# Shorter start and tail of the DLRM tower: split id load, reordered last tile, last pair chunk loaded from another queue, last first-layer pass reordered by chunk

A Trainium2 kernel in raw Bass, reviewed for correctness before it was run.

## The reference

~~~python
import numpy as np
import jax
import jax.numpy as jnp
def _softmax(x, axis=-1):
    return jax.nn.softmax(x, axis=axis)
def _gelu(x):
    return jax.nn.gelu(x, approximate=True)
def _silu(x):
    return jax.nn.silu(x)
def _sigmoid(x):
    return jax.nn.sigmoid(x)
def _layernorm(x, axis=-1, eps=1e-05):
    m = jnp.mean(x, axis=axis, keepdims=True)
    v = jnp.var(x, axis=axis, keepdims=True)
    return (x - m) / jnp.sqrt(v + eps)
def _scatter_add(tgt, idx, src, axis=0):
    return tgt.at[idx].add(src)
def _segment_sum(src, seg, n):
    return jax.ops.segment_sum(src, seg, n)
kernel_name = 'mk_dlrm_tower_d1_rec_r8_45c507'
def setup_inputs(seed: int=0):
    np.random.seed(seed)
    _w = jnp.asarray
    def _rec_inputs():
        import jax
        import jax.numpy as jnp
        _tk = jax.random.key(seed)
        ids = jnp.stack([jax.random.randint(jax.random.fold_in(_tk, 200 + f), (2048,), 0, v, jnp.int32) for f, v in enumerate([1250, 1000, 12500, 125000, 1000, 12500, 1000, 1000, 1250, 12500, 1000, 1000, 1000, 1000, 12500, 1000, 12500, 1250, 12500, 1000, 12500, 12500, 12500, 1250, 1000, 1000])], axis=1)
        tbl_0 = 0.05 * jax.random.normal(jax.random.fold_in(_tk, 500 + 0), (1250, 128), jnp.float32)
        tbl_1 = 0.05 * jax.random.normal(jax.random.fold_in(_tk, 500 + 1), (1000, 128), jnp.float32)
        tbl_2 = 0.05 * jax.random.normal(jax.random.fold_in(_tk, 500 + 2), (12500, 128), jnp.float32)
        tbl_3 = 0.05 * jax.random.normal(jax.random.fold_in(_tk, 500 + 3), (125000, 128), jnp.float32)
        tbl_4 = 0.05 * jax.random.normal(jax.random.fold_in(_tk, 500 + 4), (1000, 128), jnp.float32)
        tbl_5 = 0.05 * jax.random.normal(jax.random.fold_in(_tk, 500 + 5), (12500, 128), jnp.float32)
        tbl_6 = 0.05 * jax.random.normal(jax.random.fold_in(_tk, 500 + 6), (1000, 128), jnp.float32)
        tbl_7 = 0.05 * jax.random.normal(jax.random.fold_in(_tk, 500 + 7), (1000, 128), jnp.float32)
        tbl_8 = 0.05 * jax.random.normal(jax.random.fold_in(_tk, 500 + 8), (1250, 128), jnp.float32)
        tbl_9 = 0.05 * jax.random.normal(jax.random.fold_in(_tk, 500 + 9), (12500, 128), jnp.float32)
        tbl_10 = 0.05 * jax.random.normal(jax.random.fold_in(_tk, 500 + 10), (1000, 128), jnp.float32)
        tbl_11 = 0.05 * jax.random.normal(jax.random.fold_in(_tk, 500 + 11), (1000, 128), jnp.float32)
        tbl_12 = 0.05 * jax.random.normal(jax.random.fold_in(_tk, 500 + 12), (1000, 128), jnp.float32)
        tbl_13 = 0.05 * jax.random.normal(jax.random.fold_in(_tk, 500 + 13), (1000, 128), jnp.float32)
        tbl_14 = 0.05 * jax.random.normal(jax.random.fold_in(_tk, 500 + 14), (12500, 128), jnp.float32)
        tbl_15 = 0.05 * jax.random.normal(jax.random.fold_in(_tk, 500 + 15), (1000, 128), jnp.float32)
        tbl_16 = 0.05 * jax.random.normal(jax.random.fold_in(_tk, 500 + 16), (12500, 128), jnp.float32)
        tbl_17 = 0.05 * jax.random.normal(jax.random.fold_in(_tk, 500 + 17), (1250, 128), jnp.float32)
        tbl_18 = 0.05 * jax.random.normal(jax.random.fold_in(_tk, 500 + 18), (12500, 128), jnp.float32)
        tbl_19 = 0.05 * jax.random.normal(jax.random.fold_in(_tk, 500 + 19), (1000, 128), jnp.float32)
        tbl_20 = 0.05 * jax.random.normal(jax.random.fold_in(_tk, 500 + 20), (12500, 128), jnp.float32)
        tbl_21 = 0.05 * jax.random.normal(jax.random.fold_in(_tk, 500 + 21), (12500, 128), jnp.float32)
        tbl_22 = 0.05 * jax.random.normal(jax.random.fold_in(_tk, 500 + 22), (12500, 128), jnp.float32)
        tbl_23 = 0.05 * jax.random.normal(jax.random.fold_in(_tk, 500 + 23), (1250, 128), jnp.float32)
        tbl_24 = 0.05 * jax.random.normal(jax.random.fold_in(_tk, 500 + 24), (1000, 128), jnp.float32)
        tbl_25 = 0.05 * jax.random.normal(jax.random.fold_in(_tk, 500 + 25), (1000, 128), jnp.float32)
        _rk = jax.random.fold_in(_tk, 7)
        r_dense_features = -0.000520686 + 1.00062 * jax.random.normal(jax.random.fold_in(_rk, 101), (2048, 128), jnp.float32)
        W_top1 = 0.0405887 * jax.random.normal(jax.random.fold_in(_tk, 801), (607, 512), jnp.float32)
        W_top2 = 0.0441942 * jax.random.normal(jax.random.fold_in(_tk, 802), (512, 256), jnp.float32)
        W_top3 = 0.0625 * jax.random.normal(jax.random.fold_in(_tk, 803), (256, 1), jnp.float32)
        b_top1 = jnp.zeros((512,), jnp.float32)
        b_top2 = jnp.zeros((256,), jnp.float32)
        return (r_dense_features, ids, tbl_0, tbl_1, tbl_2, tbl_3, tbl_4, tbl_5, tbl_6, tbl_7, tbl_8, tbl_9, tbl_10, tbl_11, tbl_12, tbl_13, tbl_14, tbl_15, tbl_16, tbl_17, tbl_18, tbl_19, tbl_20, tbl_21, tbl_22, tbl_23, tbl_24, tbl_25, W_top1, b_top1, W_top2, b_top2, W_top3)
    r_dense_features, ids, tbl_0, tbl_1, tbl_2, tbl_3, tbl_4, tbl_5, tbl_6, tbl_7, tbl_8, tbl_9, tbl_10, tbl_11, tbl_12, tbl_13, tbl_14, tbl_15, tbl_16, tbl_17, tbl_18, tbl_19, tbl_20, tbl_21, tbl_22, tbl_23, tbl_24, tbl_25, W_top1, b_top1, W_top2, b_top2, W_top3 = _rec_inputs()
    def _L0_rec_setup():
        import jax, jax.numpy as jnp
        import numpy as np
        NUM_SPARSE = 26
        EMBED_DIM = 128
        BATCH = 2048
        key = jax.random.key(seed)
        k1, k2 = jax.random.split(key)
        dense_features = jax.random.normal(k1, (BATCH, EMBED_DIM), dtype=jnp.float32)
        sparse_features = jax.random.normal(k2, (BATCH, NUM_SPARSE, EMBED_DIM), dtype=jnp.float32)
        return {'dense_features': dense_features, 'sparse_features': sparse_features}
    _L0_rec_all = _L0_rec_setup()
    _L0_rec_in = {k: v for k, v in _L0_rec_all.items() if k in ()}
    del _L0_rec_all
    return {'r_dense_features': r_dense_features, 'ids': ids, 'tbl_0': tbl_0, 'tbl_1': tbl_1, 'tbl_2': tbl_2, 'tbl_3': tbl_3, 'tbl_4': tbl_4, 'tbl_5': tbl_5, 'tbl_6': tbl_6, 'tbl_7': tbl_7, 'tbl_8': tbl_8, 'tbl_9': tbl_9, 'tbl_10': tbl_10, 'tbl_11': tbl_11, 'tbl_12': tbl_12, 'tbl_13': tbl_13, 'tbl_14': tbl_14, 'tbl_15': tbl_15, 'tbl_16': tbl_16, 'tbl_17': tbl_17, 'tbl_18': tbl_18, 'tbl_19': tbl_19, 'tbl_20': tbl_20, 'tbl_21': tbl_21, 'tbl_22': tbl_22, 'tbl_23': tbl_23, 'tbl_24': tbl_24, 'tbl_25': tbl_25, 'W_top1': W_top1, 'b_top1': b_top1, 'W_top2': W_top2, 'b_top2': b_top2, 'W_top3': W_top3}
def reference(r_dense_features, ids, tbl_0, tbl_1, tbl_2, tbl_3, tbl_4, tbl_5, tbl_6, tbl_7, tbl_8, tbl_9, tbl_10, tbl_11, tbl_12, tbl_13, tbl_14, tbl_15, tbl_16, tbl_17, tbl_18, tbl_19, tbl_20, tbl_21, tbl_22, tbl_23, tbl_24, tbl_25, W_top1, b_top1, W_top2, b_top2, W_top3):
    import jax
    import jax.numpy as jnp
    def _L0_rec_ref(dense_features, sparse_features):
        import jax, jax.numpy as jnp
        import numpy as np
        NUM_SPARSE = 26
        EMBED_DIM = 128
        BATCH = 2048
        F = NUM_SPARSE + 1
        combined = jnp.concatenate([dense_features[:, None, :], sparse_features], axis=1)
        interactions = jnp.einsum('bfd,bgd->bfg', combined, combined)
        iu, ju = jnp.triu_indices(F, k=1)
        interactions_flat = interactions[:, iu, ju]
        return jnp.concatenate([dense_features, interactions_flat], axis=1)
    e = jnp.stack([tbl_0[ids[:, 0]], tbl_1[ids[:, 1]], tbl_2[ids[:, 2]], tbl_3[ids[:, 3]], tbl_4[ids[:, 4]], tbl_5[ids[:, 5]], tbl_6[ids[:, 6]], tbl_7[ids[:, 7]], tbl_8[ids[:, 8]], tbl_9[ids[:, 9]], tbl_10[ids[:, 10]], tbl_11[ids[:, 11]], tbl_12[ids[:, 12]], tbl_13[ids[:, 13]], tbl_14[ids[:, 14]], tbl_15[ids[:, 15]], tbl_16[ids[:, 16]], tbl_17[ids[:, 17]], tbl_18[ids[:, 18]], tbl_19[ids[:, 19]], tbl_20[ids[:, 20]], tbl_21[ids[:, 21]], tbl_22[ids[:, 22]], tbl_23[ids[:, 23]], tbl_24[ids[:, 24]], tbl_25[ids[:, 25]]], axis=1)
    z = _L0_rec_ref(r_dense_features, e)
    z = z.reshape(z.shape[0], -1)
    h = jnp.concatenate([z, r_dense_features], axis=1)
    h = jnp.maximum(h @ W_top1 + b_top1, 0.0)
    h = jnp.maximum(h @ W_top2 + b_top2, 0.0)
    y = h @ W_top3
    return y
_drawn_inputs = setup_inputs
def setup_inputs(seed=0):
    import zlib
    import numpy as np
    out = dict(_drawn_inputs(seed))
    spreads = {'b_top1': (0.0, 0.1), 'b_top2': (0.0, 0.1)}
    factors = {}
    for name, (base, spread) in spreads.items():
        noise = np.random.default_rng([zlib.crc32(name.encode()), seed]).standard_normal(out[name].shape)
        drawn = base * np.exp(spread * noise) if base else spread * noise
        out[name] = jnp.asarray(drawn.astype(out[name].dtype))
    for name, factor in factors.items():
        out[name] = (out[name] * factor).astype(out[name].dtype)
    return out
~~~

## The kernel before

This version passed the check below.

~~~python
from concourse import mybir
import concourse.bass as bass
F32 = mybir.dt.float32
F32R = mybir.dt.float32r
I32 = mybir.dt.int32
ALU = mybir.AluOpType
ACT = mybir.ActivationFunctionType
P = 128
BATCH = 2048
D = 128
TABLES = 26
F = TABLES + 1
SUBS = 2
TILE = SUBS * P
TILES = BATCH // TILE
HIDDEN1, HIDDEN2 = 512, 256
N1, N2 = HIDDEN1 // P, HIDDEN2 // P
ONEHOT = [1, 4, 6, 7, 10, 11, 12, 13, 15]
GATHERED = [n for n in range(TABLES) if n not in ONEHOT]
NO, NG = len(ONEHOT), len(GATHERED)
ROWS = 1000
KC = 8
KR = ROWS // KC
UNIT = 2
PER_TABLE = KC // UNIT
UNITS = PER_TABLE * NO
RING = 9
assert UNITS % RING == 0
SPRAY = KR // 16 * 16
ORDER = [0] + [1 + n for n in GATHERED] + [1 + n for n in ONEHOT]
DENSE = 0
GROUP = 4
GROUPS = [(a, min(a + GROUP, NG)) for a in range(0, NG, GROUP)]
GT = SUBS * len(GROUPS)
ALONE = NO - len(GROUPS)
QUAD = 32
QUADS = P // QUAD
BANK_I = 16
SUBW = P * F + QUAD - F
LAYER2_AFTER = (1, 2)
PART = 8
PARTS = QUAD // PART
assert PARTS == N1 == 4 and PARTS <= len(GROUPS)
SHIFTS = F // 2
PAIRS = SHIFTS * F
ZC = -(-PAIRS // P)
ZROWS = [min(P, PAIRS - c * P) for c in range(ZC)]
WIDE = F + SHIFTS
BANKS_G = QUAD // BANK_I
GRAMS = SUBS * BANKS_G
RUN = SUBS * QUAD
def z_loads():
    out = []
    for s in range(1, SHIFTS + 1):
        p = 0
        while p < F:
            q = (s - 1) * F + p
            n = min(F - p, P - q % P)
            out.append((s, p, n, q // P, q % P))
            p += n
    return out
Z_LOADS = z_loads()
Z_OF = [sum(load[3] == c for load in Z_LOADS) for c in range(ZC)]
def tower(nc, dense, ids_rows, ids_flat, tables, w1, w2, b1, b2_and_w3, y):
    from contextlib import ExitStack
    ctx = ExitStack()
    with ctx:
        def sb(name, shape, dt=F32):
            return ctx.enter_context(nc.sbuf_tensor(name, shape, dt))
        def ps(name, shape):
            return ctx.enter_context(nc.psum_tensor(name, shape, F32))
        def sem(name):
            return ctx.enter_context(nc.semaphore(name))
        ident = sb("ident", [P, P])
        ids_sb = sb("ids_sb", [P, BATCH // P, NG], I32)
        ids_now = sb("ids_now", [P, SUBS, NG], I32)
        rowid = sb("rowid", [P, KC])
        ids_oh = sb("ids_oh", [P, NO, TILE], I32)
        onehot = sb("onehot", [P, RING, UNIT, TILE], F32R)
        tab_hi = sb("tab_hi", [P, NO, KC, D], F32R)
        tab_lo = sb("tab_lo", [P, NO, KC, D], F32R)
        shared = sb("shared", [P, 2 * KC * D])
        raw = shared[:, :].rearrange("p (n r) -> p n r", n=2)
        h1 = shared[:, 0:N1 * TILE].rearrange("p (n b) -> p n b", n=N1)
        z = shared[:, N1 * TILE:(N1 + ZC) * TILE].rearrange("p (c b) -> p c b", c=ZC)
        rows = sb("rows", [P, SUBS, NG, D])
        ct = sb("ct", [P, SUBS, SUBW])
        gram = sb("gram", [P, F, RUN])
        z_hi = sb("z_hi", [P, ZC, TILE], F32R)
        z_lo = sb("z_lo", [P, ZC, TILE], F32R)
        d_in = sb("d_in", [P, TILE])
        d_hi = sb("d_hi", [P, TILE], F32R)
        d_lo = sb("d_lo", [P, TILE], F32R)
        w1_hi = sb("w1_hi", [P, ZC + 1, HIDDEN1], F32R)
        w1_lo = sb("w1_lo", [P, ZC + 1, HIDDEN1], F32R)
        w2_hi = sb("w2_hi", [P, N1, HIDDEN2], F32R)
        w2_lo = sb("w2_lo", [P, N1, HIDDEN2], F32R)
        b1_sb = sb("b1_sb", [P, N1])
        b2_w3 = sb("b2_w3", [P, 2, HIDDEN2])
        h1_hi = sb("h1_hi", [P, N1, TILE], F32R)
        h1_lo = sb("h1_lo", [P, N1, TILE], F32R)
        h2 = sb("h2", [P, SUBS, HIDDEN2])
        y_sb = sb("y_sb", [P, BATCH // P])
        y_rows = sb("y_rows", [BATCH // P, P])
        ps_t = ps("ps_t", [P, 2, GROUP * P])
        ps_o = ps("ps_o", [P, 2, 512])
        ps_g = ps("ps_g", [P, 2, 512])
        ps_m = ps("ps_m", [P, 2, 2, TILE])
        scratch = nc.dram_tensor("scratch", [P, WIDE, RUN], F32, kind="Internal")
        ids_landed = sem("ids_landed")
        raw_landed = [sem(f"raw_landed{n}") for n in range(2)]
        raw_split = sem("raw_split")
        b1_landed = sem("b1_landed")
        b2_w3_landed = sem("b2_w3_landed")
        ids_oh_landed = sem("ids_oh_landed")
        dense_landed = sem("dense_landed")
        dense_placed = sem("dense_placed")
        rows_landed = [[sem(f"rows_landed{s}_{g}") for g in range(len(GROUPS))] for s in range(SUBS)]
        consts_made = sem("consts_made")
        ids_taken = sem("ids_taken")
        table_highs = sem("table_highs")
        gathers_begun = sem("gathers_begun")
        ident_zeroed = sem("ident_zeroed")
        ct_zeroed = sem("ct_zeroed")
        weight_highs = sem("weight_highs")
        z_highs = sem("z_highs")
        dense_highs = sem("dense_highs")
        h1_highs = sem("h1_highs")
        weights_split = sem("weights_split")
        onehots_made = sem("onehots_made")
        transposed = sem("transposed")
        transposes_saved = sem("transposes_saved")
        looked_up = sem("looked_up")
        lookups_saved = sem("lookups_saved")
        gram_done = sem("gram_done")
        gram_saved = sem("gram_saved")
        scratch_written = sem("scratch_written")
        z_landed = [sem(f"z_landed{c}") for c in range(ZC)]
        z_split = sem("z_split")
        dense_split = sem("dense_split")
        layer1_done = sem("layer1_done")
        h1_saved = sem("h1_saved")
        h1_split = sem("h1_split")
        layer2_done = sem("layer2_done")
        h2_biased = sem("h2_biased")
        y_summed = sem("y_summed")
        y_transposed = sem("y_transposed")
        y_turned = sem("y_turned")
        y_stored = sem("y_stored")
        items = []
        for n in ONEHOT:
            table = tables[n].rearrange("(p c) d -> p (c d)", c=KC)
            items.append([(0, SPRAY, 0, KC * D, table[0:SPRAY]), (SPRAY, KR, 0, KC * D, table[SPRAY:KR])])
        w1_pairs = w1[D:D + PAIRS]
        items.append([(0, ZROWS[c], c * HIDDEN1, (c + 1) * HIDDEN1, w1_pairs[c * P:c * P + ZROWS[c]])
                      for c in (0, 1)])
        items.append([(0, ZROWS[2], 0, HIDDEN1, w1_pairs[2 * P:PAIRS])])
        items.append([(0, P, 0, HIDDEN1, w1[0:D]), (0, P, HIDDEN1, 2 * HIDDEN1, w1[D + PAIRS:2 * D + PAIRS])])
        items.append([(0, P, c * HIDDEN2, (c + 1) * HIDDEN2, w2[c * P:(c + 1) * P]) for c in range(N1)])
        ITEM_W1, ITEM_W1_LAST, ITEM_DENSE, ITEM_W2 = range(NO, NO + 4)
        def raw_count(n):
            return 16 * sum(len(items[m]) for m in range(n % 2, n + 1, 2))
        block = ctx.enter_context(nc.Block())
        @block.sync
        def _(sp):
            sp.dma_start(ids_sb[:, :, :], ids_rows).then_inc(ids_landed, 16)
            def stage(n):
                if n >= 2:
                    sp.wait_ge(raw_split, n - 1)
                for p0, p1, c0, c1, source in items[n]:
                    sp.dma_start(raw[p0:p1, n % 2, c0:c1], source).then_inc(raw_landed[n % 2], 16)
            def load_dense(t):
                sp.dma_start(d_in[:, :], dense[bass.ds(t, 1)].rearrange("o d b -> (o d) b")
                             ).then_inc(dense_landed, 16)
            def load_ids_oh(t):
                sp.dma_start(ids_oh[:, :, :].rearrange("p n b -> p (n b)"),
                             ids_flat[bass.ds(t, 1)].rearrange("o n -> (o n)")
                             .partition_broadcast(P)).then_inc(ids_oh_landed, 16)
            def collect_pairs(t, first, last):
                if first:
                    sp.wait_ge(weights_split, 1)
                else:
                    sp.wait_ge(z_split, t * ZC)
                sp.wait_ge(gram_saved, t * GRAMS + GRAMS)
                sp.dma_start(scratch[:, 0:F, :], gram[:, :, :]).then_inc(scratch_written, 16)
                sp.dma_start(scratch[:, F:WIDE, :], gram[:, 0:SHIFTS, :]).then_inc(scratch_written, 16)
                if not last:
                    sp.wait_ge(dense_split, t + 1)
                    sp.wait_ge(dense_placed, t + 1)
                    load_dense(t + 1)
                sp.wait_ge(scratch_written, t * 32 + 32)
                for s, p, n, c, q in Z_LOADS:
                    source = bass.AP(scratch, (p * WIDE + p + s) * RUN,
                                     [[(WIDE + 1) * RUN, n], [QUAD * WIDE * RUN, QUADS], [1, RUN]])
                    sp.dma_start(z[q:q + n, c, :].rearrange("p (j r) -> p j r", j=QUADS),
                                 source).then_inc(z_landed[c], 16)
            load_ids_oh(0)
            stage(0)
            stage(1)
            load_dense(0)
            sp.dma_start(b1_sb[:, :], b1).then_inc(b1_landed, 16)
            sp.dma_start(b2_w3[:, :, :].rearrange("p n b -> p (n b)"), b2_and_w3.partition_broadcast(P)
                         ).then_inc(b2_w3_landed, 16)
            for n in range(2, len(items)):
                if n == NO + 2:
                    sp.wait_ge(onehots_made, UNITS)
                    load_ids_oh(1)
                stage(n)
            def tile(t, first, last):
                if not (first or last):
                    sp.wait_ge(onehots_made, t * UNITS + UNITS)
                    load_ids_oh(t + 1)
                collect_pairs(t, first, last)
            tile(0, True, False)
            with sp.Fori(1, TILES - 1) as t:
                tile(t, False, False)
            tile(TILES - 1, False, True)
            sp.wait_ge(y_turned, 1)
            sp.dma_start(y.rearrange("(s p) o -> s (p o)", p=P), y_rows[:, :]).then_inc(y_stored, 16)
            sp.wait_ge(y_stored, 16)
        @block.gpsimd
        def _(pool):
            pool.iota(rowid[:, :], [[1, KC]], base=0, channel_multiplier=KC,
                      allow_small_or_imprecise_dtypes=True).then_inc(consts_made, 1)
            pool.memset(ident[:, :], 0.0).then_inc(ident_zeroed, 1)
            pool.wait_ge(ident_zeroed, 1)
            pool.affine_select(out=ident[:, :], in_=ident[:, :], compare_op=ALU.not_equal, fill=1.0, base=0,
                               pattern=[[-1, P]], channel_multiplier=1).then_inc(consts_made, 1)
            pool.wait_ge(ids_landed, 16)
            def tile(t, first):
                for s in range(SUBS):
                    if not first:
                        pool.wait_ge(transposed, t * GT - (SUBS - 1 - s) * len(GROUPS))
                    pool.tensor_copy(ids_now[:, s, :], ids_sb[:, bass.ds(t * SUBS + s, 1), :]
                                     .rearrange("p o f -> p (o f)")).then_inc(ids_taken, 1)
                    pool.wait_ge(ids_taken, t * SUBS + s + 1)
                    pool.sem_inc(gathers_begun, 1)
                    for k, n in enumerate(GATHERED):
                        pool.indirect_dma_start(rows[:, s, k, :], None, tables[n],
                                                bass.IndirectOffsetOnAxis(ap=ids_now[:, s, k:k + 1], axis=0)
                                                ).then_inc(rows_landed[s][k // GROUP], 16)
            tile(0, True)
            with pool.Fori(1, TILES) as t:
                tile(t, False)
        @block.tensor
        def _(pe):
            def transposes(t, s, g, first):
                a, b = GROUPS[g]
                pe.wait_ge(rows_landed[s][g], t * (16 * (b - a)) + 16 * (b - a))
                n = s * len(GROUPS) + g
                if not (first and n < 2):
                    pe.wait_ge(transposes_saved, t * GT + (n - 1))
                for f in range(a, b):
                    mm = pe.transpose(ps_t[:, n % 2, (f - a) * P:(f - a + 1) * P], rows[:, s, f, :], ident[:, :])
                mm.then_inc(transposed, 1)
            def lookup(t, k, first):
                if first:
                    pe.wait_ge(raw_split, k + 1)
                if not (first and k < 2):
                    pe.wait_ge(lookups_saved, t * NO + max(k - 1, 0))
                for c in range(KC):
                    unit, at = PER_TABLE * k + c // UNIT, c % UNIT
                    if at == 0:
                        pe.wait_ge(onehots_made, t * UNITS + unit + 1)
                    for part, tab in enumerate((tab_hi, tab_lo)):
                        mm = pe.matmul(ps_o[:, k % 2, 0:TILE], tab[0:KR, k, c, :], onehot[0:KR, unit % RING, at, :],
                                       start=(c == 0 and part == 0), stop=(c == KC - 1 and part == 1))
                    if at == UNIT - 1:
                        mm.then_inc(looked_up, 1)
            def dot_products(t, s, parts, first):
                for part in parts:
                    if part == 0:
                        pe.wait_ge(transposes_saved, t * GT + (s + 1) * len(GROUPS))
                        if s == 0:
                            pe.wait_ge(dense_placed, t + 1)
                            pe.wait_ge(lookups_saved, t * NO + NO)
                    bank = part * PART // BANK_I
                    if part * PART % BANK_I == 0 and not (first and s == 0):
                        pe.wait_ge(gram_saved, t * GRAMS + ((s - 1) * BANKS_G + bank + 1))
                    for i in range(part * PART, (part + 1) * PART):
                        for j in range(QUADS):
                            at = (j * QUAD + i) * F
                            mm = pe.matmul(ps_g[j * QUAD:(j + 1) * QUAD, bank, i % BANK_I * F:(i % BANK_I + 1) * F],
                                           ct[:, s, at:at + QUAD], ct[:, s, at:at + F],
                                           start=True, stop=True, skip_group_check=True)
                    if (part + 1) * PART % BANK_I == 0:
                        mm.then_inc(gram_done, 1)
            def layer(out, chunks, ready):
                for c, (w_hi, w_lo, x_hi, x_lo) in enumerate(chunks):
                    ready(c)
                    for m, (w, x) in enumerate(((w_hi, x_hi), (w_hi, x_lo), (w_lo, x_hi))):
                        mm = pe.matmul(out, w, x, start=(c == 0 and m == 0), stop=(c == len(chunks) - 1 and m == 2))
                return mm
            def layer1(t, n, first):
                if n == 0:
                    if first:
                        pe.wait_ge(weights_split, 1)
                    else:
                        pe.wait_ge(h2_biased, t * SUBS)
                    pe.wait_ge(dense_split, t + 1)
                def ready(c):
                    if n == 0 and c > 0:
                        pe.wait_ge(z_split, t * ZC + c)
                cols = slice(n * P, (n + 1) * P)
                chunks = [(w1_hi[:, ZC, cols], w1_lo[:, ZC, cols], d_hi[:, :], d_lo[:, :])]
                for c, k in enumerate(ZROWS):
                    chunks.append((w1_hi[0:k, c, cols], w1_lo[0:k, c, cols], z_hi[0:k, c, :], z_lo[0:k, c, :]))
                mm = layer(ps_m[:, n // 2, n % 2, :], chunks, ready)
                if n % 2 == 1:
                    mm.then_inc(layer1_done, 1)
            def layer2(t, s):
                def ready(c):
                    if s == 0 and c % 2 == 0:
                        pe.wait_ge(h1_split, t * (N1 // 2) + c // 2 + 1)
                samples = slice(s * P, (s + 1) * P)
                layer(ps_m[:, s, 0, :], [(h1_hi[:, c, samples], h1_lo[:, c, samples], w2_hi[:, c, :],
                                          w2_lo[:, c, :]) for c in range(N1)], ready).then_inc(layer2_done, 1)
            pe.wait_ge(consts_made, 2)
            for k in range(NO):
                if k >= ALONE:
                    transposes(0, 0, k - ALONE, True)
                lookup(0, k, True)
            pe.wait_ge(ct_zeroed, 1)
            for part in range(PARTS):
                transposes(0, 1, part, True)
                if part == PARTS - 1:
                    for g in range(PARTS, len(GROUPS)):
                        transposes(0, 1, g, True)
                dot_products(0, 0, [part], True)
            for part in range(PARTS):
                dot_products(0, 1, [part], True)
                if part % 2 == 1:
                    lookup(1, part // 2, False)
            def tile(t, early, last):
                for k in range(2 if early else 0, NO):
                    if k >= ALONE:
                        transposes(t, 0, k - ALONE, False)
                    lookup(t, k, False)
                    if k in LAYER2_AFTER and not early:
                        layer2(t - 2, LAYER2_AFTER.index(k))
                for part in range(PARTS):
                    transposes(t, 1, part, False)
                    if part == PARTS - 1:
                        for g in range(PARTS, len(GROUPS)):
                            transposes(t, 1, g, False)
                    dot_products(t, 0, [part], False)
                    if part % 2 == 1 and not last:
                        layer1(t - 1, part // 2, early)
                for part in range(PARTS):
                    dot_products(t, 1, [part], False)
                    if part % 2 == 1 and not last:
                        layer1(t - 1, 2 + part // 2, early)
                if last:
                    for n in range(N1):
                        layer1(t - 1, n, False)
                    for s in range(SUBS):
                        layer2(t - 1, s)
            tile(1, True, False)
            with pe.Fori(2, TILES - 1) as t:
                tile(t, False, False)
            tile(TILES - 1, False, True)
            for n in range(N1):
                layer1(TILES - 1, n, False)
            for s in range(SUBS):
                layer2(TILES - 1, s)
            pe.wait_ge(y_summed, TILES * SUBS)
            pe.transpose(ps_t[0:BATCH // P, 0, 0:P], y_sb[:, :], ident[:, :]).then_inc(y_transposed, 1)
        @block.scalar
        def _(act):
            def save_high(k):
                act.wait_ge(raw_landed[k % 2], raw_count(k))
                act.activation(tab_hi[0:KR, k, :, :].rearrange("p c d -> p (c d)"), raw[0:KR, k % 2, :],
                               ACT.Copy).then_inc(table_highs, 1)
            def save_transposes(t, s, g):
                a, b = GROUPS[g]
                n = s * len(GROUPS) + g
                act.wait_ge(transposed, t * GT + n + 1)
                act.activation(ct[:, s, 0:P * F].rearrange("p (b f) -> p b f", f=F)[:, :, 1 + a:1 + b],
                               ps_t[:, n % 2, 0:(b - a) * P].rearrange("p (f b) -> p b f", b=P),
                               ACT.Copy).then_inc(transposes_saved, 1)
            def save_lookup(t, k):
                act.wait_ge(looked_up, t * UNITS + PER_TABLE * (k + 1))
                act.activation(ct[:, :, 0:P * F].rearrange("p s (b f) -> p s b f", f=F)[:, :, :, 1 + NG + k],
                               ps_o[:, k % 2, 0:TILE].rearrange("p (s b) -> p s b", s=SUBS),
                               ACT.Copy).then_inc(lookups_saved, 1)
            def place_dense(t):
                act.wait_ge(dense_landed, t * 16 + 16)
                act.activation(ct[:, :, 0:P * F].rearrange("p s (j i f) -> p j s i f", j=QUADS, f=F)[:, :, :, :, DENSE],
                               d_in[:, :].rearrange("p (j s i) -> p j s i", j=QUADS, s=SUBS),
                               ACT.Copy).then_inc(dense_placed, 1)
            def save_gram(t, s, bank, first):
                act.wait_ge(gram_done, t * GRAMS + s * BANKS_G + bank + 1)
                if not first and s == 0 and bank == 0:
                    act.wait_ge(scratch_written, t * 32)
                act.activation(gram[:, :, :].rearrange("p g (s c i) -> p s c i g", s=SUBS, c=BANKS_G)[:, s, bank],
                               ps_g[:, bank, 0:BANK_I * F].rearrange("p (i g) -> p i g", g=F),
                               ACT.Copy).then_inc(gram_saved, 1)
            def save_h1(t, pair, first):
                if pair == 0:
                    if first:
                        act.wait_ge(b1_landed, 16)
                    else:
                        act.wait_ge(h1_split, t * (N1 // 2))
                act.wait_ge(layer1_done, t * (N1 // 2) + pair + 1)
                for m in range(2):
                    n = 2 * pair + m
                    act.activation(h1[:, n, :].rearrange("p (s j i) -> p j s i", s=SUBS, j=QUADS),
                                   ps_m[:, pair, m, :].rearrange("p (j s i) -> p j s i", s=SUBS, j=QUADS), ACT.Relu,
                                   bias=b1_sb[:, n:n + 1]).then_inc(h1_saved, 1)
            for k in range(NO):
                if k == 0:
                    save_high(0)
                    save_high(1)
                    place_dense(0)
                if k >= ALONE:
                    save_transposes(0, 0, k - ALONE)
                if k + 2 < NO:
                    save_high(k + 2)
                save_lookup(0, k)
            for part in range(PARTS):
                save_transposes(0, 1, part)
                if part == PARTS - 1:
                    for g in range(PARTS, len(GROUPS)):
                        save_transposes(0, 1, g)
                if part % 2 == 1:
                    save_gram(0, 0, part // 2, True)
            for bank in range(BANKS_G):
                save_gram(0, 1, bank, False)
            def tile(t, first_mlp, last):
                for k in range(NO):
                    if k == ALONE:
                        place_dense(t)
                    if k >= ALONE:
                        save_transposes(t, 0, k - ALONE)
                    save_lookup(t, k)
                for part in range(PARTS):
                    save_transposes(t, 1, part)
                    if part == PARTS - 1:
                        for g in range(PARTS, len(GROUPS)):
                            save_transposes(t, 1, g)
                    if part % 2 == 1:
                        save_gram(t, 0, part // 2, False)
                if not last:
                    save_h1(t - 1, 0, first_mlp)
                for bank in range(BANKS_G):
                    save_gram(t, 1, bank, False)
                if last:
                    save_h1(t - 1, 0, False)
                save_h1(t - 1, 1, first_mlp)
            tile(1, True, False)
            with act.Fori(2, TILES - 1) as t:
                tile(t, False, False)
            tile(TILES - 1, False, True)
            for pair in range(N1 // 2):
                save_h1(TILES - 1, pair, False)
            act.wait_ge(y_transposed, 1)
            act.activation(y_rows[:, :], ps_t[0:BATCH // P, 0, 0:P], ACT.Copy).then_inc(y_turned, 1)
        @block.vector
        def _(dve):
            def split(high, low, source, highs, count):
                dve.tensor_copy(high, source).then_inc(highs, 1)
                dve.wait_ge(highs, count)
                return dve.tensor_tensor(low, source, high, ALU.subtract)
            def split_table(k):
                dve.wait_ge(table_highs, k + 1)
                dve.tensor_tensor(tab_lo[0:KR, k, :, :].rearrange("p c d -> p (c d)"), raw[0:KR, k % 2, :],
                                  tab_hi[0:KR, k, :, :].rearrange("p c d -> p (c d)"),
                                  ALU.subtract).then_inc(raw_split, 1)
            def output(t):
                for s in range(SUBS):
                    dve.wait_ge(layer2_done, t * SUBS + s + 1)
                    dve.tensor_tensor(h2[:, s, :], ps_m[:, s, 0, :], b2_w3[:, 0, :], ALU.add).then_inc(h2_biased, 1)
                    dve.wait_ge(h2_biased, t * SUBS + s + 1)
                    dve.scalar_tensor_tensor(h2[:, s, :], h2[:, s, :], 0.0, b2_w3[:, 1, :], ALU.max, ALU.mult,
                                             accum_out=y_sb[:, bass.ds(t * SUBS + s, 1)]).then_inc(y_summed, 1)
            def onehots(t, units, first):
                for unit in units:
                    k, c = unit // PER_TABLE, unit % PER_TABLE * UNIT
                    if not (first and unit < RING):
                        dve.wait_ge(looked_up, t * UNITS + (unit - RING + 1))
                    shape = [P, UNIT, TILE]
                    dve.tensor_tensor(onehot[:, unit % RING, :, :],
                                      ids_oh[:, k, :].unsqueeze(1).broadcast_to(shape),
                                      rowid[:, c:c + UNIT].unsqueeze(2).broadcast_to(shape),
                                      ALU.is_equal).then_inc(onehots_made, 1)
            def first_onehots(t):
                dve.wait_ge(ids_oh_landed, t * 16 + 16)
                onehots(t, range(RING), False)
            def split_weights():
                for n, (c0, c1) in enumerate(((0, ZC - 1), (ZC - 1, ZC))):
                    item, k = ITEM_W1 + n, ZROWS[c0]
                    dve.wait_ge(raw_landed[item % 2], raw_count(item))
                    split(w1_hi[0:k, c0:c1, :].rearrange("p c n -> p (c n)"),
                          w1_lo[0:k, c0:c1, :].rearrange("p c n -> p (c n)"),
                          raw[0:k, item % 2, 0:(c1 - c0) * HIDDEN1], weight_highs, n + 1).then_inc(raw_split, 1)
                item = ITEM_DENSE
                dve.wait_ge(raw_landed[item % 2], raw_count(item))
                both = h2[:, :, :].rearrange("p c n -> p (c n)")
                dve.tensor_tensor(both, raw[:, item % 2, 0:HIDDEN1], raw[:, item % 2, HIDDEN1:2 * HIDDEN1],
                                  ALU.add).then_inc(raw_split, 1)
                dve.wait_ge(raw_split, item + 1)
                split(w1_hi[:, ZC, :], w1_lo[:, ZC, :], both, weight_highs, 3)
                item = ITEM_W2
                dve.wait_ge(raw_landed[item % 2], raw_count(item))
                split(w2_hi[:, :, :].rearrange("p c n -> p (c n)"), w2_lo[:, :, :].rearrange("p c n -> p (c n)"),
                      raw[:, item % 2, :], weight_highs, 4).then_inc(weights_split, 1)
            def split_z(t, first):
                if not first:
                    dve.wait_ge(layer1_done, t * (N1 // 2))
                for c, k in enumerate(ZROWS):
                    dve.wait_ge(z_landed[c], t * (16 * Z_OF[c]) + 16 * Z_OF[c])
                    split(z_hi[0:k, c, :], z_lo[0:k, c, :], z[0:k, c, :],
                          z_highs, t * ZC + c + 1).then_inc(z_split, 1)
            def split_h1(t, pair):
                dve.wait_ge(h1_saved, t * N1 + 2 * pair + 2)
                two = slice(2 * pair, 2 * pair + 2)
                split(h1_hi[:, two, :], h1_lo[:, two, :], h1[:, two, :],
                      h1_highs, t * (N1 // 2) + pair + 1).then_inc(h1_split, 1)
            def split_dense(t, first):
                dve.wait_ge(dense_landed, t * 16 + 16)
                if not first:
                    dve.wait_ge(layer1_done, t * (N1 // 2))
                split(d_hi[:, :], d_lo[:, :], d_in[:, :], dense_highs, t + 1).then_inc(dense_split, 1)
            dve.memset(ct[:, :, P * F:SUBW], 0.0).then_inc(ct_zeroed, 1)
            dve.wait_ge(consts_made, 1)
            dve.wait_ge(ids_oh_landed, 16)
            onehots(0, range(RING), True)
            for k in range(NO):
                split_table(k)
                if k >= 1:
                    onehots(0, range(RING + (k - 1) * PER_TABLE, min(RING + k * PER_TABLE, UNITS)), True)
            first_onehots(1)
            split_weights()
            split_dense(0, True)
            def tile(t, early, last):
                onehots(t, range(RING, UNITS), False)
                if not early:
                    output(t - 2)
                split_z(t - 1, early)
                if not last:
                    first_onehots(t + 1)
                for pair in range(N1 // 2):
                    split_h1(t - 1, pair)
                split_dense(t, False)
            dve.wait_ge(b2_w3_landed, 16)
            tile(1, True, False)
            with dve.Fori(2, TILES - 1) as t:
                tile(t, False, False)
            tile(TILES - 1, False, True)
            output(TILES - 2)
            split_z(TILES - 1, False)
            for pair in range(N1 // 2):
                split_h1(TILES - 1, pair)
            output(TILES - 1)
def kernel(**inputs):
    import numpy as np
    import concourse.bacc as bacc
    from concourse.bass_utils import run_bass_kernel_spmd as run
    nc = bacc.Bacc("TRN2", target_bir_lowering=False, num_devices=1)
    host = {k: np.asarray(v) for k, v in inputs.items()}
    natural = {}
    for a in range(F):
        for b in range(a + 1, F):
            natural[a, b] = len(natural)
    order = []
    for s in range(1, SHIFTS + 1):
        for p in range(F):
            a, b = ORDER[p], ORDER[(p + s) % F]
            order.append(natural[min(a, b), max(a, b)])
    w1_rows = np.array([*range(D), *(D + q for q in order), *range(D + PAIRS, 2 * D + PAIRS)])
    ids = host["ids"]
    arrays = {
        "dense": host["r_dense_features"].reshape(TILES, SUBS, QUADS, QUAD, D).transpose(0, 4, 2, 1, 3)
        .reshape(TILES, D, TILE),
        "ids_rows": ids[:, GATHERED].reshape(BATCH // P, P, NG).transpose(1, 0, 2),
        "ids_flat": ids[:, ONEHOT].reshape(TILES, TILE, NO).transpose(0, 2, 1).reshape(TILES, NO * TILE),
        "w1": host["W_top1"][w1_rows],
        "w2": host["W_top2"],
        "b1": host["b_top1"].reshape(N1, P).T,
        "b2_and_w3": np.concatenate([host["b_top2"], host["W_top3"][:, 0]]),
    }
    arrays |= {f"tbl_{n}": host[f"tbl_{n}"] for n in range(TABLES)}
    arrays = {k: np.ascontiguousarray(a) for k, a in arrays.items()}
    arrays = {f"in_{k}": a for k, a in arrays.items()}
    aps = {k[3:]: nc.dram_tensor(k, a.shape, mybir.dt.from_np(a.dtype), kind="ExternalInput").ap()
           for k, a in arrays.items()}
    y = nc.dram_tensor("y", (BATCH, 1), F32, kind="ExternalOutput").ap()
    tables = [aps[f"tbl_{n}"] for n in range(TABLES)]
    tower(nc, aps["dense"], aps["ids_rows"], aps["ids_flat"], tables, aps["w1"], aps["w2"],
          aps["b1"], aps["b2_and_w3"], y)
    return run(nc, [arrays], core_ids=[0]).results[0]["y"]
~~~

## The change

The change trims latency at both ends of the kernel. At the start, the ids of the first two one-hot tables arrive in their own small DMA, so one-hot building begins earlier, and the weight splits move ahead of tile 1's first one-hots. At the end, `layer2(t - 2)` and its `output` move off the critical path of the last tile, and the Pool queue issues the third chunk of pair loads beside SP's. The last tile's first layer runs chunk by chunk over all four column blocks, so that the matmuls of a chunk start as soon as that chunk has been split.

~~~diff
--- before.py
+++ after.py
@@ -25,8 +25,9 @@
 PER_TABLE = KC // UNIT
 UNITS = PER_TABLE * NO
 RING = 9
 assert UNITS % RING == 0
+IDS_FIRST = 2
 SPRAY = KR // 16 * 16
 ORDER = [0] + [1 + n for n in GATHERED] + [1 + n for n in ONEHOT]
 DENSE = 0
 GROUP = 4
@@ -111,8 +112,9 @@
         raw_landed = [sem(f"raw_landed{n}") for n in range(2)]
         raw_split = sem("raw_split")
         b1_landed = sem("b1_landed")
         b2_w3_landed = sem("b2_w3_landed")
+        ids_oh_first_landed = sem("ids_oh_first_landed")
         ids_oh_landed = sem("ids_oh_landed")
         dense_landed = sem("dense_landed")
         dense_placed = sem("dense_placed")
         rows_landed = [[sem(f"rows_landed{s}_{g}") for g in range(len(GROUPS))] for s in range(SUBS)]
@@ -135,8 +137,9 @@
         gram_done = sem("gram_done")
         gram_saved = sem("gram_saved")
         scratch_written = sem("scratch_written")
         z_landed = [sem(f"z_landed{c}") for c in range(ZC)]
+        z_last_landed = sem("z_last_landed")
         z_split = sem("z_split")
         dense_split = sem("dense_split")
         layer1_done = sem("layer1_done")
         h1_saved = sem("h1_saved")
@@ -159,8 +162,13 @@
         items.append([(0, P, c * HIDDEN2, (c + 1) * HIDDEN2, w2[c * P:(c + 1) * P]) for c in range(N1)])
         ITEM_W1, ITEM_W1_LAST, ITEM_DENSE, ITEM_W2 = range(NO, NO + 4)
         def raw_count(n):
             return 16 * sum(len(items[m]) for m in range(n % 2, n + 1, 2))
+        def load_pairs(eng, load, landed):
+            s, p, n, c, q = load
+            source = bass.AP(scratch, (p * WIDE + p + s) * RUN,
+                             [[(WIDE + 1) * RUN, n], [QUAD * WIDE * RUN, QUADS], [1, RUN]])
+            eng.dma_start(z[q:q + n, c, :].rearrange("p (j r) -> p j r", j=QUADS), source).then_inc(landed, 16)
         block = ctx.enter_context(nc.Block())
         @block.sync
         def _(sp):
             sp.dma_start(ids_sb[:, :, :], ids_rows).then_inc(ids_landed, 16)
@@ -188,15 +196,16 @@
                     sp.wait_ge(dense_split, t + 1)
                     sp.wait_ge(dense_placed, t + 1)
                     load_dense(t + 1)
                 sp.wait_ge(scratch_written, t * 32 + 32)
-                for s, p, n, c, q in Z_LOADS:
-                    source = bass.AP(scratch, (p * WIDE + p + s) * RUN,
-                                     [[(WIDE + 1) * RUN, n], [QUAD * WIDE * RUN, QUADS], [1, RUN]])
-                    sp.dma_start(z[q:q + n, c, :].rearrange("p (j r) -> p j r", j=QUADS),
-                                 source).then_inc(z_landed[c], 16)
-            load_ids_oh(0)
-            stage(0)
+                for load in Z_LOADS:
+                    if not (last and load[3] == ZC - 1):
+                        load_pairs(sp, load, z_landed[load[3]])
+            for a, b, landed in ((0, IDS_FIRST, ids_oh_first_landed), (IDS_FIRST, NO, ids_oh_landed)):
+                sp.dma_start(ids_oh[:, a:b, :].rearrange("p n b -> p (n b)"),
+                             ids_flat[0, a * TILE:b * TILE].partition_broadcast(P)).then_inc(landed, 16)
+                if a == 0:
+                    stage(0)
             stage(1)
             load_dense(0)
             sp.dma_start(b1_sb[:, :], b1).then_inc(b1_landed, 16)
             sp.dma_start(b2_w3[:, :, :].rearrange("p n b -> p (n b)"), b2_and_w3.partition_broadcast(P)
@@ -241,8 +250,13 @@
                                                 ).then_inc(rows_landed[s][k // GROUP], 16)
             tile(0, True)
             with pool.Fori(1, TILES) as t:
                 tile(t, False)
+            pool.wait_ge(z_split, (TILES - 1) * ZC)
+            pool.wait_ge(scratch_written, TILES * 32)
+            for load in Z_LOADS:
+                if load[3] == ZC - 1:
+                    load_pairs(pool, load, z_last_landed)
         @block.tensor
         def _(pe):
             def transposes(t, s, g, first):
                 a, b = GROUPS[g]
@@ -307,8 +321,24 @@
                     chunks.append((w1_hi[0:k, c, cols], w1_lo[0:k, c, cols], z_hi[0:k, c, :], z_lo[0:k, c, :]))
                 mm = layer(ps_m[:, n // 2, n % 2, :], chunks, ready)
                 if n % 2 == 1:
                     mm.then_inc(layer1_done, 1)
+            def layer1_by_chunk(t):
+                pe.wait_ge(h2_biased, t * SUBS)
+                pe.wait_ge(dense_split, t + 1)
+                operands = [(w1_hi[:, ZC, :], w1_lo[:, ZC, :], d_hi[:, :], d_lo[:, :])]
+                for c, k in enumerate(ZROWS):
+                    operands.append((w1_hi[0:k, c, :], w1_lo[0:k, c, :], z_hi[0:k, c, :], z_lo[0:k, c, :]))
+                for c, (w_hi, w_lo, x_hi, x_lo) in enumerate(operands):
+                    if c > 0:
+                        pe.wait_ge(z_split, t * ZC + c)
+                    for n in range(N1):
+                        cols = slice(n * P, (n + 1) * P)
+                        for m, (w, x) in enumerate(((w_hi, x_hi), (w_hi, x_lo), (w_lo, x_hi))):
+                            mm = pe.matmul(ps_m[:, n // 2, n % 2, :], w[:, cols], x, start=(c == 0 and m == 0),
+                                           stop=(c == ZC and m == 2), skip_group_check=True)
+                        if n % 2 == 1 and c == ZC:
+                            mm.then_inc(layer1_done, 1)
             def layer2(t, s):
                 def ready(c):
                     if s == 0 and c % 2 == 0:
                         pe.wait_ge(h1_split, t * (N1 // 2) + c // 2 + 1)
@@ -335,9 +365,9 @@
                 for k in range(2 if early else 0, NO):
                     if k >= ALONE:
                         transposes(t, 0, k - ALONE, False)
                     lookup(t, k, False)
-                    if k in LAYER2_AFTER and not early:
+                    if k in LAYER2_AFTER and not (early or last):
                         layer2(t - 2, LAYER2_AFTER.index(k))
                 for part in range(PARTS):
                     transposes(t, 1, part, False)
                     if part == PARTS - 1:
@@ -350,18 +380,19 @@
                     dot_products(t, 1, [part], False)
                     if part % 2 == 1 and not last:
                         layer1(t - 1, 2 + part // 2, early)
                 if last:
+                    for s in range(SUBS):
+                        layer2(t - 2, s)
                     for n in range(N1):
                         layer1(t - 1, n, False)
                     for s in range(SUBS):
                         layer2(t - 1, s)
             tile(1, True, False)
             with pe.Fori(2, TILES - 1) as t:
                 tile(t, False, False)
             tile(TILES - 1, False, True)
-            for n in range(N1):
-                layer1(TILES - 1, n, False)
+            layer1_by_chunk(TILES - 1)
             for s in range(SUBS):
                 layer2(TILES - 1, s)
             pe.wait_ge(y_summed, TILES * SUBS)
             pe.transpose(ps_t[0:BATCH // P, 0, 0:P], y_sb[:, :], ident[:, :]).then_inc(y_transposed, 1)
@@ -503,13 +534,16 @@
                 item = ITEM_W2
                 dve.wait_ge(raw_landed[item % 2], raw_count(item))
                 split(w2_hi[:, :, :].rearrange("p c n -> p (c n)"), w2_lo[:, :, :].rearrange("p c n -> p (c n)"),
                       raw[:, item % 2, :], weight_highs, 4).then_inc(weights_split, 1)
-            def split_z(t, first):
+            def split_z(t, first, last=False):
                 if not first:
                     dve.wait_ge(layer1_done, t * (N1 // 2))
                 for c, k in enumerate(ZROWS):
-                    dve.wait_ge(z_landed[c], t * (16 * Z_OF[c]) + 16 * Z_OF[c])
+                    if last and c == ZC - 1:
+                        dve.wait_ge(z_last_landed, 16 * Z_OF[c])
+                    else:
+                        dve.wait_ge(z_landed[c], t * (16 * Z_OF[c]) + 16 * Z_OF[c])
                     split(z_hi[0:k, c, :], z_lo[0:k, c, :], z[0:k, c, :],
                           z_highs, t * ZC + c + 1).then_inc(z_split, 1)
             def split_h1(t, pair):
                 dve.wait_ge(h1_saved, t * N1 + 2 * pair + 2)
@@ -522,22 +556,27 @@
                     dve.wait_ge(layer1_done, t * (N1 // 2))
                 split(d_hi[:, :], d_lo[:, :], d_in[:, :], dense_highs, t + 1).then_inc(dense_split, 1)
             dve.memset(ct[:, :, P * F:SUBW], 0.0).then_inc(ct_zeroed, 1)
             dve.wait_ge(consts_made, 1)
-            dve.wait_ge(ids_oh_landed, 16)
-            onehots(0, range(RING), True)
+            dve.wait_ge(ids_oh_first_landed, 16)
+            onehots(0, range(IDS_FIRST * PER_TABLE), True)
             for k in range(NO):
                 split_table(k)
-                if k >= 1:
+                if k == 0:
+                    dve.wait_ge(ids_oh_landed, 16)
+                    onehots(0, range(IDS_FIRST * PER_TABLE, RING), True)
+                else:
                     onehots(0, range(RING + (k - 1) * PER_TABLE, min(RING + k * PER_TABLE, UNITS)), True)
+            split_weights()
             first_onehots(1)
-            split_weights()
             split_dense(0, True)
             def tile(t, early, last):
                 onehots(t, range(RING, UNITS), False)
-                if not early:
+                if not (early or last):
                     output(t - 2)
                 split_z(t - 1, early)
+                if last:
+                    output(t - 2)
                 if not last:
                     first_onehots(t + 1)
                 for pair in range(N1 // 2):
                     split_h1(t - 1, pair)
@@ -547,9 +586,9 @@
             with dve.Fori(2, TILES - 1) as t:
                 tile(t, False, False)
             tile(TILES - 1, False, True)
             output(TILES - 2)
-            split_z(TILES - 1, False)
+            split_z(TILES - 1, False, True)
             for pair in range(N1 // 2):
                 split_h1(TILES - 1, pair)
             output(TILES - 1)
 def kernel(**inputs):
~~~

## The check

The check is the build for the chip, then a run in the instruction-level simulator with its race detector on. The run must end, and the outputs must be finite and agree with the reference within bounds. The ways it can end:

A. it passes
B. a data race: two accesses to the same memory (SBUF, PSUM or DRAM) that nothing orders, a PSUM bank conflict among them
C. a semaphore race: a wait that different increments can meet, or an increment or clear that is not ordered with a wait and can change what the wait sees
D. deadlock or hang: instructions wait on each other for ever, whether the build finds the cycle, the simulator stops, or the run times out
E. NaN or inf turns up in an output or on the way
F. wrong values: finite, but they differ from the reference by more than the check allows
G. a read of memory that was never written or still holds another tile's data, or an access out of bounds
H. the build refuses the kernel: no space, an operand or instruction that the hardware rules do not allow, or a check of the builder such as low-precision accumulation
I. the chip stops the program with an error

## The review, before the run

**PSUM `ps_m` in `layer1_by_chunk` (least trusted).** `ps_m` is `[P, 2, 2, TILE]` in fp32. One `[2, TILE]` half is 512 fp32, exactly one 2 KiB bank. Blocks n=0 and n=1 therefore share one bank, and n=2 and n=3 share the other. All four write all 128 partitions.

The old `layer1` finished all 12 matmuls of block n before block n+1 began. The new loop has c outside and n inside, with `start=(c == 0 and m == 0)`, so two accumulation groups are open in a bank at once.

The Trainium skill's page "PSUM — Partial Sum Buffer" says that a first matmul clears the written-bits of the whole bank over the quadrants it writes. It does not clear only its own columns. Traced on bank 0:
- c=0, n=0: start sets the bits of columns 0–255, and m=1 and m=2 accumulate. This is the dense chunk.
- c=0, n=1: start clears the bits of all 512 columns, then sets 256–511.
- c=1, n=0, m=0: start is False but the bits of 0–255 are clear, so the matmul overwrites. The dense partial sum is lost.
- From there the bits are set and chunks 1 to 3 accumulate correctly.

Bank 1 behaves the same way for n=2. Hidden units 0–127 and 256–383 of tile 7 thus lose the dense product, while n=1 and n=3 keep it.

`skip_group_check=True` turns off the check that could object and does not alter the bits. `dot_products` uses the same flag safely because each of its matmuls is a complete group.

Size of the error: the dense product sums 128 terms with two weights of about 0.04 each, a spread near 0.65. The pair terms give roughly 0.12. Half of the hidden layer is then badly wrong for samples 1792–2047, with finite values far beyond rounding.

**Last tile order.** PE runs `layer2(5)` after tile 7's dot products. It needs `h1_split` 11 and 12, which DVE made in tile 6. DVE runs `split_z(6)`, then `output(5)`. `split_z(6)` needs `layer1_done` 12 and z from `collect_pairs(6)`, neither of which needs `output(5)`. `layer1(6)` waits for `h2_biased` 12 and `layer1_by_chunk(7)` for 14, which `output(6)` supplies after `layer2(6)`. There is no cycle, and the waits also cover reuse of `ps_m`.

**`layer1_done`.** The function increments after n=1 and n=3 at c=3, reaching 15 and 16. `save_h1(7, pair)` waits for the same values, and the banks are complete by then, so no bank is read while being written.

**Pool loads of z chunk 2.** `pool.wait_ge(z_split, (TILES - 1) * ZC)` is 21, so the reads of tile 6's z are over. `scratch_written` 256 means that both scratch writes of all eight tiles have landed. `Z_OF[2]` is 4 (14+27+27+27 = 95 rows), so `z_last_landed` reaches 64, the value DVE waits for. SP skips exactly these loads. Source and destination are both fp32, so no cast is involved.

**Id load.** `ids_oh_first_landed` 16 guards units 0–7, which read tables 0 and 1. `ids_oh_landed` 16 guards unit 8 onward. Later loads raise it to `t * 16 + 16` as before, and `load_ids_oh(1)` still waits for 36 one-hots. Both slices have matching sizes.

**`split_weights` before `first_onehots(1)`.** Stages 9–12 need `raw_split` 8–11 and `onehots_made` 36, all reached without tile 1's one-hots. PE's `lookup(1, 0)` only waits longer. `raw`, `h1` and `z` still change owner through `weights_split`.

**Other.** SBUF use is unchanged, there are two more semaphores, and no uninitialised read was found. The remaining doubt is whether the simulator clears bits for the whole bank or per element.

Chances: A 8%, B 2%, C 1%, D 2%, E 1%, F 83%, G 1%, H 1%, I 1%.

Forecast: F

## The result

The version gave wrong values.

~~~text
output 0 (2048, 1): relative error 2.420e-01 (under 2e-2 is asked for); farthest at (1995, 0): 0.30711501836776733 for 0.7950584292411804
~~~

## The repair

A later version passed the same check. Against the failing version:

~~~diff
--- before.py
+++ after.py
@@ -107,6 +107,7 @@
         ps_o = ps("ps_o", [P, 2, 512])
         ps_g = ps("ps_g", [P, 2, 512])
         ps_m = ps("ps_m", [P, 2, 2, TILE])
+        ps_last = [ps_o[:, 0, 0:TILE], ps_o[:, 1, 0:TILE], ps_t[:, 0, 0:TILE], ps_t[:, 1, 0:TILE]]
         scratch = nc.dram_tensor("scratch", [P, WIDE, RUN], F32, kind="Internal")
         ids_landed = sem("ids_landed")
         raw_landed = [sem(f"raw_landed{n}") for n in range(2)]
@@ -323,7 +324,6 @@
                 if n % 2 == 1:
                     mm.then_inc(layer1_done, 1)
             def layer1_by_chunk(t):
-                pe.wait_ge(h2_biased, t * SUBS)
                 pe.wait_ge(dense_split, t + 1)
                 operands = [(w1_hi[:, ZC, :], w1_lo[:, ZC, :], d_hi[:, :], d_lo[:, :])]
                 for c, k in enumerate(ZROWS):
@@ -334,7 +334,7 @@
                     for n in range(N1):
                         cols = slice(n * P, (n + 1) * P)
                         for m, (w, x) in enumerate(((w_hi, x_hi), (w_hi, x_lo), (w_lo, x_hi))):
-                            mm = pe.matmul(ps_m[:, n // 2, n % 2, :], w[:, cols], x, start=(c == 0 and m == 0),
+                            mm = pe.matmul(ps_last[n], w[:, cols], x, start=(c == 0 and m == 0),
                                            stop=(c == ZC and m == 2), skip_group_check=True)
                         if n % 2 == 1 and c == ZC:
                             mm.then_inc(layer1_done, 1)
@@ -426,7 +426,7 @@
                 act.activation(gram[:, :, :].rearrange("p g (s c i) -> p s c i g", s=SUBS, c=BANKS_G)[:, s, bank],
                                ps_g[:, bank, 0:BANK_I * F].rearrange("p (i g) -> p i g", g=F),
                                ACT.Copy).then_inc(gram_saved, 1)
-            def save_h1(t, pair, first):
+            def save_h1(t, pair, first, source=None):
                 if pair == 0:
                     if first:
                         act.wait_ge(b1_landed, 16)
@@ -435,8 +435,9 @@
                 act.wait_ge(layer1_done, t * (N1 // 2) + pair + 1)
                 for m in range(2):
                     n = 2 * pair + m
+                    ps = source[n] if source else ps_m[:, pair, m, :]
                     act.activation(h1[:, n, :].rearrange("p (s j i) -> p j s i", s=SUBS, j=QUADS),
-                                   ps_m[:, pair, m, :].rearrange("p (j s i) -> p j s i", s=SUBS, j=QUADS), ACT.Relu,
+                                   ps.rearrange("p (j s i) -> p j s i", s=SUBS, j=QUADS), ACT.Relu,
                                    bias=b1_sb[:, n:n + 1]).then_inc(h1_saved, 1)
             for k in range(NO):
                 if k == 0:
@@ -483,7 +484,7 @@
                 tile(t, False, False)
             tile(TILES - 1, False, True)
             for pair in range(N1 // 2):
-                save_h1(TILES - 1, pair, False)
+                save_h1(TILES - 1, pair, False, ps_last)
             act.wait_ge(y_transposed, 1)
             act.activation(y_rows[:, :], ps_t[0:BATCH // P, 0, 0:P], ACT.Copy).then_inc(y_turned, 1)
         @block.vector
@@ -535,10 +536,11 @@
                 dve.wait_ge(raw_landed[item % 2], raw_count(item))
                 split(w2_hi[:, :, :].rearrange("p c n -> p (c n)"), w2_lo[:, :, :].rearrange("p c n -> p (c n)"),
                       raw[:, item % 2, :], weight_highs, 4).then_inc(weights_split, 1)
-            def split_z(t, first, last=False):
-                if not first:
+            def split_z(t, first, last=False, chunks=range(ZC)):
+                if not first and 0 in chunks:
                     dve.wait_ge(layer1_done, t * (N1 // 2))
-                for c, k in enumerate(ZROWS):
+                for c in chunks:
+                    k = ZROWS[c]
                     if last and c == ZC - 1:
                         dve.wait_ge(z_last_landed, 16 * Z_OF[c])
                     else:
@@ -586,8 +588,9 @@
             with dve.Fori(2, TILES - 1) as t:
                 tile(t, False, False)
             tile(TILES - 1, False, True)
+            split_z(TILES - 1, False, True, range(ZC - 1))
             output(TILES - 2)
-            split_z(TILES - 1, False, True)
+            split_z(TILES - 1, False, True, range(ZC - 1, ZC))
             for pair in range(N1 // 2):
                 split_h1(TILES - 1, pair)
             output(TILES - 1)
~~~

## Which parts matter

Each of these was run through the same check:

- the repair without its part at lines 326 to 326 (from `pe.wait_ge(h2_biased, t * SUBS)`) of the failing version: passed the check
- the repair without its part at lines 538 to 590 (from `def split_z(t, first, last=False):`) of the failing version: passed the check
- only the part of the repair at lines 326 to 326 (from `pe.wait_ge(h2_biased, t * SUBS)`) of the failing version: failed with a data race ("PsumBankConflict: PSUM bank conflict (core 0): DVE READ(ps_m) and the earlier PE WRITE(ps_m) both use PSUM bank 6, partitions 0-31, and nothing orders them: the earlier instruction is PE instruction #3982 and engine DVE is only synchronized with PE instructions through #3964. Two engines may not access one 2048-byte PSUM bank within the same 32-partition quadrant at the same time, reads included and whether or not their bytes overlap (here partitions 0-127 on PE and 0-127 on DVE): the bank is one single-ported RAM per partition and the hardware does not ")
- the repair without its part at lines 438 to 439 (from `act.activation(h1[:, n, :].rearrange("p (s j i) -> p j s i", s=SUBS, j`) of the failing version: gave wrong values ("output 0 (2048, 1): relative error 4.405e-01 (under 2e-2 is asked for); farthest at (1973, 0): 0.06640418618917465 for -0.7229200601577759")
- the repair without its part at lines 486 to 486 (from `save_h1(TILES - 1, pair, False)`) of the failing version: gave wrong values ("output 0 (2048, 1): relative error 4.405e-01 (under 2e-2 is asked for); farthest at (1973, 0): 0.06640418618917465 for -0.7229200601577759")
- only the part of the repair at lines 110 to 110 (from `scratch = nc.dram_tensor("scratch", [P, WIDE, RUN], F32, kind="Interna`) of the failing version: gave wrong values, as before

## Why

**Cause.** `layer1_by_chunk` writes four accumulation groups into `ps_m[:, n // 2, n % 2, :]`. `ps_m` is `[P, 2, 2, TILE]` fp32 with `TILE` 256, so each `[2, TILE]` half is 512 fp32, one 2 KiB bank. Blocks n=0 and n=1 share a bank, and n=2 and n=3 share the other. With `c` in the outer loop and `n` in the inner one, both groups of a bank are open at once, and both start with `start=(c == 0 and m == 0)`.

**Order of events in one bank.** A start clears the written-bits of the whole bank on the quadrants it writes, not only those of its own columns.
1. c=0, n=0: the start and two accumulating matmuls leave the dense product in columns 0–255.
2. c=0, n=1: its start clears the bits of all 512 columns and sets 256–511 again.
3. c=1, n=0, m=0: no start, but the bits of 0–255 are clear, so the matmul overwrites the dense product instead of adding to it.
4. Everything later accumulates.

Blocks 0 and 2 lose the dense chunk; blocks 1 and 3 keep it. `skip_group_check=True` is set on these matmuls. The values stay finite, so the comparison reports "relative error 2.420e-01".

The farthest sample is 1995. There are 2048 / 256 = 8 tiles, and tile 7 covers 1792–2047. Only that tile takes `layer1_by_chunk(TILES - 1)`.

**What cures it.** `ps_last` gives each block its own bank: the halves of `ps_o` and of `ps_t` are 512 fp32 each. The matmul then writes `ps_last[n]` in the same loop order with the same start flags, so sharing the bank was the fault. This is a cure; no check was loosened.

The rest of the needed repair makes the reader follow the writer. Without lines 438–439, or without line 486, `save_h1` still reads `ps_m`, which then holds older results. Both runs gave 4.405e-01. Defining `ps_last` alone (line 110) changed nothing. No run drops the matmul line alone; the code says it is needed.

**What does not matter.** The repair passed without its part at line 326 and passed without lines 538–590. Neither is part of the cure. Removing line 326's wait alone gave a PSUM bank conflict on bank 6. While the chunks still go to `ps_m`, `pe.wait_ge(h2_biased, t * SUBS)` keeps PE off a bank that DVE is reading. It became removable once the output moved. Leaving out both parts together was not run.

**A smaller repair, not run.** Keep `ps_m` and start only the first group of each bank: `start=(c == 0 and m == 0 and n % 2 == 0)`. The other group's first matmul finds its bits clear and overwrites. The columns are disjoint, so this is the idiom the Trainium skill's PSUM page allows.

**Not settled.** The tool names only the farthest sample. No run shows which hidden blocks were wrong or that tiles 0–6 were right. Those follow from the code.

## On a chip

It would do harm on a chip. The Trainium skill's page "PSUM — Partial Sum Buffer" reports from trn2 measurements that a second start in the same bank and quadrant makes the first group's next matmul overwrite its partial sum, with no error raised. No run on a chip is shown here.

## The review in hindsight

The review was right in cause and letter. The deciding step was to size `ps_m` in banks: "Blocks n=0 and n=1 therefore share one bank". It then followed the bits across the swapped loops to "The dense partial sum is lost". The reported sample, 1995, lies in the range it named, 1792–2047.

It also saw that `skip_group_check=True` is harmless in `dot_products`, because each matmul there is a complete group, while here it turns off a check that could object and does not alter the bits.

Its remaining doubt, whether the simulator clears bits for the whole bank or per element, is answered by the runs. The same loop order and start flags pass once each block has a bank of its own.

Its estimate of the error's size, about 0.65 for the dense product against 0.12 for the pairs, fits a large error but was not measured by any run.

## What to carry to other kernels

When a loop over output blocks is moved inside the loop over contraction chunks, count how many accumulation groups are then open in each PSUM bank, in bytes against 2 KiB. A start clears the written-bits of the whole bank on the quadrants it writes, so two open groups there cannot both use it: give each its own bank, or, where the groups use disjoint columns, set start on nothing but the first matmul issued in that bank. When the output moves to other banks, move every reader too, and check which waits guarded the old bank before dropping any, and which guard the new one.
